# A change to a kernel

A Trainium2 kernel in Tile for eight cores. Each change is traced through the code before it is run; then its result is given, and at the end why.

## The inputs

From the reference program:

~~~python
kernel_name = 'mk_decoder_postln_d1_seqx_r4_0e3bf9'
~~~

The reference program's inputs, by name, type and shape, before any split over the cores:

~~~text
x: bfloat16 [8, 112, 512]
ctx_512: bfloat16 [8, 375, 128]
L0_attn_wq_down: bfloat16 [384, 512]
L0_attn_wq_up: bfloat16 [2048, 384]
L0_attn_wq_rope: bfloat16 [1024, 384]
L0_attn_q_norm_w: bfloat16 [384]
L0_attn_wkv_down: bfloat16 [128, 512]
L0_attn_kv_norm_w: bfloat16 [128]
L0_attn_wkv_up: bfloat16 [4096, 128]
L0_attn_wk_rope: bfloat16 [64, 512]
L0_attn_wo: bfloat16 [512, 2048]
L0_xattn_Wq: bfloat16 [512, 512]
L0_xattn_Wkv_expand: bfloat16 [1024, 128]
L0_xattn_Wout: bfloat16 [512, 512]
L0_ffn_gate_w: bfloat16 [512, 16]
L0_ffn_gate_b: bfloat16 [16]
L0_ffn_ew1: bfloat16 [16, 512, 128]
L0_ffn_eb1: bfloat16 [16, 128]
L0_ffn_ew2: bfloat16 [16, 128, 512]
L0_ffn_eb2: bfloat16 [16, 512]
L0_ffn_sw1: bfloat16 [2, 512, 2048]
L0_ffn_sb1: bfloat16 [2, 2048]
L0_ffn_sw2: bfloat16 [2, 2048, 512]
L0_ffn_sb2: bfloat16 [2, 512]
~~~

## The kernel

This version passes the check below.

~~~python
import contextlib
import math
import ml_dtypes
import numpy as np
import concourse.bass as bass
import concourse.tile as tile
from concourse import mybir
from concourse.libnrt import PhysicalAddress, get_dma_mask_from_physical, logical_to_physical_core_id
BF = mybir.dt.bfloat16
F16 = mybir.dt.float16
F32 = mybir.dt.float32
ACT = mybir.ActivationFunctionType
ALU = mybir.AluOpType
AX = mybir.AxisListType
POOL = mybir.EngineType.Pool
T = 112
D = 512
ALL = ("core_a", "core_b", "hbm")
QUAD = ("core_b", "hbm")
NEG = -1.0e30
ARMS = 512
def input_shard_spec():
    return {
        "x": (ALL, None, None),
        "ctx_512": (ALL, None, None),
        "L0_attn_wq_up": (QUAD, None),
        "L0_attn_wq_rope": (QUAD, None),
        "L0_attn_wkv_up": (QUAD, None),
        "L0_attn_wo": (None, QUAD),
        "L0_xattn_Wq": (QUAD, None),
        "L0_xattn_Wkv_expand": (QUAD, None),
        "L0_xattn_Wout": (None, QUAD),
    }
def _consts():
    bf = ml_dtypes.bfloat16
    c = np.zeros((128, 128 + T), np.float32)
    c[:, :128] = np.eye(128)
    q = np.arange(T)
    c[:T, 128:240] = np.where(q[None, :] > q[:, None], NEG, 0.0)
    inv = 1.0 / 10000.0 ** (np.arange(0, 64, 2, dtype=np.float64) / 64)
    fr = np.outer(np.arange(T), inv)
    rope = np.zeros((128, 2 * T + 96), np.float32)
    ct, sn = np.cos(fr).T, np.sin(fr).T
    for h in range(2):
        for two in range(2):
            rows = slice(64 * two + 32 * h, 64 * two + 32 * h + 32)
            rope[rows, 0:T] = ct
            rope[rows, T : 2 * T] = sn if two else -sn
    rope[:T, 2 * T : 2 * T + 32] = np.cos(fr)
    rope[:T, 2 * T + 32 : 2 * T + 64] = -np.sin(fr)
    rope[:T, 2 * T + 64 : 2 * T + 96] = np.sin(fr)
    return c.astype(bf), rope
def _peers(arm):
    base = arm.logical - arm.logical % 8
    out = []
    for r in range(8):
        pa = PhysicalAddress.from_phys(logical_to_physical_core_id(base + r, arm.node_id_4, trn_type="TRN2"))
        out.append((pa, get_dma_mask_from_physical(arm.pa.phys, pa.phys)))
    return out
def kernel(tc, ins, outs):
    nc = tc.nc
    out = outs[0]
    I = {k.replace("L0_", ""): v for k, v in ins.items()}
    V, S, P, G = nc.vector, nc.scalar, nc.tensor, nc.gpsimd
    carr, rarr = _consts()
    cdram = nc.inline_tensor(carr, name="kconst")
    rdram = nc.inline_tensor(rarr, name="krope")
    with contextlib.ExitStack() as st:
        pool = st.enter_context(tc.tile_pool(name="sb", bufs=1))
        ov = st.enter_context(tc.tile_pool(name="ov", bufs=1))
        wk = st.enter_context(tc.tile_pool(name="wk", bufs=2))
        pmm = st.enter_context(tc.tile_pool(name="pmm", bufs=5, space=bass.MemoryType.PSUM))
        ptp = st.enter_context(tc.tile_pool(name="ptp", bufs=2, space=bass.MemoryType.PSUM))
        pac = st.enter_context(tc.tile_pool(name="pac", bufs=1, space=bass.MemoryType.PSUM))
        def sb(shape, name, dt=BF):
            return pool.tile(shape, dt, name=name)
        def mm_t():
            return pmm.tile([128, 512], F32, name="mmp", tag="mm")
        def tp_t(dt=BF):
            return ptp.tile([128, 512 if dt == F32 else 1024], dt, name="tpp", tag="tp")
        S.preload_act_table_set("natural_log_exp_and_others")
        every = [sb([T, 4, D], f"every{h}") for h in range(2)]
        st.enter_context(tc.manual_schedule(engines={mybir.EngineType.SP}))
        con = sb([128, 240], "con")
        rope = sb([128, 2 * T + 96], "rope", F32)
        xs = sb([T, D], "xs")
        wqd = ov.tile([128, 3, 512], BF, name="wqd", offset=32768)
        wkd = ov.tile([128, 2, 512], BF, name="wkd", offset=35840)
        nwb = sb([T, 512], "nwb")
        ctx = sb([T, 128], "ctx")
        gw = sb([128, 4, 16], "gw")
        gb = sb([T, 16], "gb")
        bia = sb([48, 128], "bia")
        b2 = sb([18, 512], "b2")
        sw1 = [sb([128, 4, 1024], f"sw1_{q}") for q in range(4)]
        ew1 = [sb([128, 8, 512], f"ew1_{q}") for q in range(2)]
        sw2 = [sb([128, 8, 512], f"sw2_{q}") for q in range(2)]
        def part(t, lo, n, k):
            return t[:].rearrange("p a b -> p (a b)")[:, lo : lo + n].rearrange("p (k c) -> p k c", k=k)
        wqu = part(sw1[0], 0, 1536, 4)
        wkvu = part(sw1[0], 1536, 1024, 8)
        wqr = part(sw1[0], 2560, 768, 2)
        wos = part(sw1[1], 0, 2048, 4)
        mineC = part(sw1[1], 2048, 1280, 1)[:, 0, :].bitcast(F16)
        xwq = part(sw1[2], 0, 512, 4)
        xwo = part(sw1[2], 512, 512, 4)
        xwkv = part(sw1[2], 1024, 256, 2)
        def load_sw1(q):
            src = I["ffn_sw1"][q // 2, :, (q % 2) * 1024 : (q % 2 + 1) * 1024].rearrange("(p k) h -> p k h", k=4)
            nc.sync.dma_start(sw1[q][:], src)
        def load_sw2(q):
            src = I["ffn_sw2"][q // 2, (q % 2) * 1024 : (q % 2 + 1) * 1024, :].rearrange("(j p) d -> p j d", p=128)
            nc.sync.dma_start(sw2[q][:], src)
        nc.sync.dma_start(con[:], cdram[:, :])
        nc.scalar.dma_start(xs[:], I["x"][0, :, :])
        nc.sync.dma_start(wqr, I["attn_wq_rope"].rearrange("(h p) c -> p h c", p=128))
        nc.scalar.dma_start(wqd[:], I["attn_wq_down"].rearrange("(j p) d -> p j d", p=128))
        nc.sync.dma_start(wqu, I["attn_wq_up"].rearrange("(h p) c -> p h c", p=128))
        nc.sync.dma_start(wkvu, I["attn_wkv_up"].rearrange("(h p) c -> p h c", p=128))
        nc.sync.dma_start(wkd[:, 0, :], I["attn_wkv_down"][:, :])
        nc.sync.dma_start(wkd[0:64, 1, :], I["attn_wk_rope"][:, :])
        nc.sync.dma_start(rope[:], rdram[:, :])
        nc.sync.dma_start(nwb[:, 0:384], I["attn_q_norm_w"].rearrange("(o e) -> o e", o=1).broadcast_to([T, 384]))
        nc.sync.dma_start(nwb[:, 384:512], I["attn_kv_norm_w"].rearrange("(o e) -> o e", o=1).broadcast_to([T, 128]))
        nc.sync.dma_start(wos, I["attn_wo"].rearrange("(j p) c -> p j c", p=128))
        nc.sync.dma_start(xwq, I["xattn_Wq"].rearrange("p (k c) -> p k c", k=4))
        nc.sync.dma_start(xwkv, I["xattn_Wkv_expand"].rearrange("(k p) c -> p k c", p=128))
        nc.sync.dma_start(xwo, I["xattn_Wout"].rearrange("(k p) c -> p k c", p=128))
        nc.sync.dma_start(ctx[:], I["ctx_512"][0, 0:T, :])
        nc.sync.dma_start(bia[0:32, :], I["ffn_sb1"].rearrange("s (j p) -> (s j) p", p=128))
        nc.sync.dma_start(bia[32:48, :], I["ffn_eb1"][:, :])
        nc.sync.dma_start(gw[:], I["ffn_gate_w"].rearrange("(p k) e -> p k e", k=4))
        nc.sync.dma_start(gb[:], I["ffn_gate_b"].rearrange("(o e) -> o e", o=1).broadcast_to([T, 16]))
        nc.sync.dma_start(b2[0:16, :], I["ffn_eb2"][:, :])
        nc.sync.dma_start(b2[16:18, :], I["ffn_sb2"][:, :])
        ident = con[:, 0:128]
        mask = con[0:T, 128:240]
        cosT = rope[:, 0:T]
        sinT = rope[:, T : 2 * T]
        cosN = rope[0:T, 2 * T : 2 * T + 32]
        sinN = rope[0:T, 2 * T + 32 : 2 * T + 96]
        def const(name, val):
            t = sb([128, 1], name, F32)
            V.memset(t[:], val)
            return t
        eps6 = const("eps6", 1e-6)
        eps5 = const("eps5", 1e-5)
        lsc = const("lsc", -0.5 * math.log(192.0))
        krr = sb([T, 4, 2, 2, 32], "krr", F16)
        V.memset(krr[:], 0.0)
        kbd = sb([128, 4, 4, T], "kbd", F16)
        V.memset(kbd[:], 0.0)
        vpad = sb([T, 4, 4, 128], "vpad", F16)
        V.memset(vpad[:], 0.0)
        comb = sb([T, 18], "comb")
        V.memset(comb[:], 1.0)
        id16 = sb([128, 128], "id16", F16)
        V.tensor_copy(id16[:], ident)
        a1 = [sb([128, 2, 3, 192], "a1_0", F16), sb([128, 3, 1152], "a1_r", F16)]
        a2 = [ov.tile([128, 2048], F16, name="a2_0", offset=0), ov.tile([128, 3, 2048], F16, name="a2_r", offset=4096)]
        bo = [ov.tile([128, 2048], F16, name="bo_0", offset=16384), ov.tile([128, 3, 2048], F16, name="bo_r", offset=20480)]
        agC = sb([128, 4, 1280], "agC", F16)
        x3 = sb([T, D], "x3")
        def rope_w(s):
            return a1[0][:] if s == 0 else a1[1][:, s - 1, :].rearrange("p (c ch f) -> p c ch f", c=2, ch=3)
        def abs_w(s):
            return a2[0][:] if s == 0 else a2[1][:, s - 1, :]
        def out_w(s):
            return bo[0][:] if s == 0 else bo[1][:, s - 1, :]
        with tc.collective(
            replica_groups=[list(range(8))], shared_outs=[a1[1][:], a2[1][:], bo[1][:], agC[:], every[0][:], every[1][:]], sems=6
        ) as cc:
            def gather(dst, src, k, own):
                for arm in tc.SwitchCoreId([POOL], n=ARMS):
                    peers = _peers(arm)
                    me = arm.logical % 8
                    first = me - me % 4
                    pieces = []
                    for i in range(0 if own else 1, 4):
                        r = first + (me + i) % 4
                        slot = me % 4 if own else (me - r) % 4 - 1
                        pa = peers[r][0]
                        pieces.append(([src], [bass.Dst(dst[:, slot, :], rid=pa.rid, pnc=pa.pnc, write_sem=cc.sems[k].sem)]))
                    cc.remote_dma_fused(
                        [bass.RemoteDMATransfer(dma_engine_mask=0xFFFF, pieces=pieces, alu_op=bass.HOSTGEN_ALU_COPY)]
                    )
                cc.wait_inc(cc.sems[k], 64 if own else 48, acquire=[dst])
            tp = tp_t()
            for c in range(2):
                for ch in range(3):
                    P.transpose(tp[:, (c * 3 + ch) * 128 : (c * 3 + ch + 1) * 128], wqr[:, c, ch * 128 : (ch + 1) * 128], ident)
            tv = tp[:, 0:768].rearrange("p (ch hi two) -> p ch two hi", ch=6, two=2)
            av = a1[0][:].rearrange("p c ch f -> p (c ch) f")
            V.tensor_copy(av[:, :, 0:128].rearrange("p ch (two hi) -> p ch two hi", two=2), tv)
            V.tensor_copy(av[:, :, 128:192], tv[:, :, 0, :])
            gather(a1[1][:], a1[0][:].rearrange("p c ch f -> p (c ch f)"), 0, False)
            tp = tp_t()
            for k in range(4):
                P.transpose(tp[:, k * T : (k + 1) * T], xs[:, k * 128 : (k + 1) * 128], ident[0:T, 0:T])
            xT = sb([128, 4, T], "xT")
            V.tensor_copy(xT[:].rearrange("p k t -> p (k t)"), tp[:, 0 : 4 * T])
            for ch in range(3):
                pa = mm_t()
                for hh in range(4):
                    P.matmul(
                        pa[:, hh * 128 : hh * 128 + 128],
                        wqu[:, hh, ch * 128 : (ch + 1) * 128],
                        wkvu[:, 2 * hh, :],
                        start=True,
                        stop=True,
                    )
                (S.copy if ch == 1 else V.tensor_copy)(a2[0][:, ch * 512 : (ch + 1) * 512], pa[:, :])
            tp = tp_t()
            for hh in range(4):
                P.transpose(tp[:, hh * 128 : (hh + 1) * 128], wkvu[:, 2 * hh + 1, :], ident)
            S.copy(a2[0][:, 1536:2048], tp[:, 0:512])
            gather(a2[1][:], a2[0][:], 1, False)
            load_sw1(0)
            wdT = ov.tile([128, 4, 576], BF, name="wdT", offset=37888)
            ps = mm_t()
            ps2 = mm_t()
            for j in range(5):
                tp = tp_t()
                n = 64 if j == 4 else 128
                for k in range(4):
                    src = wqd[:, j, k * 128 : (k + 1) * 128] if j < 3 else wkd[0:n, j - 3, k * 128 : (k + 1) * 128]
                    P.transpose(tp[:, k * 128 : k * 128 + n], src, ident[0:n, 0:n])
                tv = tp[:, 0:512].rearrange("p (k n) -> p k n", k=4)
                if j == 4:
                    V.tensor_copy(
                        wdT[:, :, 512:576].rearrange("p k (two i) -> p k two i", two=2),
                        tv[:, :, 0:64].rearrange("p k (i two) -> p k two i", two=2),
                    )
                else:
                    (S.copy if j % 2 else V.tensor_copy)(wdT[:, :, j * 128 : (j + 1) * 128], tv)
            for k in range(4):
                P.matmul(ps[0:T, :], xT[:, k, :], wdT[:, k, 0:512], start=(k == 0), stop=(k == 3))
            for k in range(4):
                P.matmul(ps2[0:T, 0:64], xT[:, k, :], wdT[:, k, 512:576], start=(k == 0), stop=(k == 3))
            junk = sb([T, 512], "junk")
            ss = sb([T, 2], "ss", F32)
            S.activation(junk[:, 0:384], ps[0:T, 0:384], ACT.Square, scale=1.0 / math.sqrt(384.0), accum_out=ss[:, 0:1])
            S.activation(junk[:, 384:512], ps[0:T, 384:512], ACT.Square, scale=1.0 / math.sqrt(128.0), accum_out=ss[:, 1:2])
            lg = sb([T, 2], "lg", F32)
            S.activation(lg[:], ss[:], ACT.Ln, bias=eps6[0:T, :])
            rst = sb([T, 2], "rst", F32)
            S.activation(rst[:, 0:1], lg[:, 0:1], ACT.Exp, scale=-0.5, bias=lsc[0:T, :])
            S.activation(rst[:, 1:2], lg[:, 1:2], ACT.Exp, scale=-0.5)
            k1 = sb([T, 2, 32], "k1", F32)
            k2 = sb([T, 2, 32], "k2", F32)
            V.tensor_mul(k1[:], ps2[0:T, 0:64].rearrange("p (two i) -> p two i", two=2), cosN.unsqueeze(1).broadcast_to([T, 2, 32]))
            V.tensor_mul(k2[:, 0, :], ps2[0:T, 32:64], sinN[:, 0:32])
            V.tensor_mul(k2[:, 1, :], ps2[0:T, 0:32], sinN[:, 32:64])
            V.tensor_add(k1[:], k1[:], k2[:])
            qn = sb([T, 384], "qn", F16)
            kvn = sb([T, 128], "kvn", F16)
            V.scalar_tensor_tensor(qn[:], ps[0:T, 0:384], rst[:, 0:1], nwb[:, 0:384], ALU.mult, ALU.mult)
            V.scalar_tensor_tensor(kvn[:], ps[0:T, 384:512], rst[:, 1:2], nwb[:, 384:512], ALU.mult, ALU.mult)
            for h in range(2):
                V.tensor_copy(krr[:, h, :, h, :], k1[:])
            for h in range(2):
                V.tensor_sub(krr[:, 2 + h, :, h, :], k1[:], krr[:, h, :, h, :])
            qcT = sb([128, 3, T], "qcT", F16)
            kvcT = sb([128, T], "kvcT", F16)
            kpad = sb([128, 4, T], "kpad", F16)
            tp = tp_t(F16)
            for j in range(3):
                P.transpose(tp[:, j * T : (j + 1) * T], qn[:, j * 128 : (j + 1) * 128], id16[0:T, 0:T])
            P.transpose(tp[:, 3 * T : 4 * T], kvn[:], id16[0:T, 0:T])
            for v in range(4):
                P.transpose(
                    tp[:, (4 + v) * T : (5 + v) * T], krr[:, v].rearrange("p a b c -> p (a b c)"), id16[0:T, 0:T]
                )
            V.tensor_copy(qcT[:].rearrange("p k t -> p (k t)"), tp[:, 0 : 3 * T])
            S.copy(kvcT[:], tp[:, 3 * T : 4 * T])
            S.copy(kpad[:].rearrange("p k t -> p (k t)"), tp[:, 4 * T : 8 * T])
            for hf in range(2):
                tp = tp_t()
                for hh in range(2):
                    for j in range(4):
                        P.transpose(
                            tp[:, hh * 512 + j * 128 : hh * 512 + (j + 1) * 128],
                            wos[:, j, (2 * hf + hh) * 128 : (2 * hf + hh + 1) * 128],
                            ident,
                        )
                (S.copy if hf else V.tensor_copy)(bo[0][:, hf * 1024 : (hf + 1) * 1024], tp[:])
            gather(bo[1][:], bo[0][:], 2, False)
            tp = tp_t()
            for k in range(4):
                P.transpose(tp[:, k * 128 : (k + 1) * 128], xwq[:, k, :], ident)
                P.transpose(tp[:, 512 + k * 128 : 640 + k * 128], xwo[:, k, :], ident)
            S.copy(mineC[:, 0:512], tp[:, 0:512])
            V.tensor_copy(mineC[:, 512:1024], tp[:, 512:1024])
            tp = tp_t()
            for k in range(2):
                P.transpose(tp[:, k * 128 : (k + 1) * 128], xwkv[:, k, :], ident)
            S.copy(mineC[:, 1024:1280], tp[:, 0:256])
            gather(agC[:], mineC, 3, True)
            load_sw1(1)
            load_sw2(0)
            load_sw2(1)
            load_sw1(2)
            load_sw1(3)
            tp = tp_t()
            P.transpose(tp[:, 0:T], ctx[:], ident[0:T, 0:T])
            P.transpose(tp[:, 128:176], bia[:], ident[0:48, 0:48])
            ctxT = sb([128, T], "ctxT")
            S.copy(ctxT[:], tp[:, 0:T])
            b1 = sb([128, 48], "b1", F32)
            V.tensor_copy(b1[:], tp[:, 128:176])
            maskb = mask.unsqueeze(1).broadcast_to([T, 4, T])
            qaT = sb([128, 16, T], "qaT", F16)
            qhi = sb([128, 8, T], "qhi", F16)
            qlo = sb([128, 8, T], "qlo", F16)
            vv = sb([T, 16, 128], "vv", F16)
            y = pac.tile([128, 512], F32, name="y", tag="acc")
            tiles = {}
            def f2(ap):
                return ap.rearrange("p a b -> p (a b)")
            def vproj(g):
                ps = mm_t()
                P.matmul(ps[0:T, :], kvcT[:], abs_w(g)[:, 1536:2048], start=True, stop=True)
                (S.copy if g % 2 else V.tensor_copy)(f2(vv[:, 4 * g : 4 * g + 4, :]), ps[0:T, :])
            def queries(g):
                ps = mm_t()
                for sw in range(2):
                    for c in range(2):
                        for ch in range(3):
                            P.matmul(
                                ps[:, (2 * sw + c) * T : (2 * sw + c + 1) * T],
                                rope_w(g)[:, c, ch, 64 * sw : 64 * sw + 128],
                                qcT[:, ch, :],
                                start=(ch == 0),
                                stop=(ch == 2),
                            )
                t1 = wk.tile([128, 2, T], F32, name="t1")
                t2 = wk.tile([128, 2, T], F32, name="t2")
                V.tensor_mul(t1[:], ps[:, 0 : 2 * T].rearrange("p (c t) -> p c t", c=2), cosT.unsqueeze(1).broadcast_to([128, 2, T]))
                V.tensor_mul(
                    t2[:], ps[:, 2 * T : 4 * T].rearrange("p (c t) -> p c t", c=2), sinT.unsqueeze(1).broadcast_to([128, 2, T])
                )
                V.tensor_add(f2(t1[:]), f2(t1[:]), f2(t2[:]))
                S.copy(f2(qhi[:, 2 * g : 2 * g + 2, :]), f2(t1[:]))
                tiles["t1", g] = t1
                ps = mm_t()
                for j in range(4):
                    for ch in range(3):
                        P.matmul(
                            ps[:, j * T : (j + 1) * T],
                            abs_w(g)[:, ch * 512 + j * 128 : ch * 512 + (j + 1) * 128],
                            qcT[:, ch, :],
                            start=(ch == 0),
                            stop=(ch == 2),
                        )
                S.copy(f2(qaT[:, 4 * g : 4 * g + 4, :]), ps[:, 0 : 4 * T])
            def scores(g):
                V.tensor_sub(f2(qlo[:, 2 * g : 2 * g + 2, :]), f2(tiles["t1", g][:]), f2(qhi[:, 2 * g : 2 * g + 2, :]))
                ps = mm_t()
                P.matmul(ps[0:T, 0 : 4 * T], ident[0:T, 0:T], maskb, start=True, stop=False)
                for j in range(4):
                    P.matmul(ps[0:T, j * T : (j + 1) * T], qaT[:, 4 * g + j, :], kvcT[:], start=False, stop=False)
                for c in range(2):
                    o = ps[0:T, 2 * c * T : 2 * (c + 1) * T]
                    P.matmul(o, qhi[:, 2 * g + c, :], kpad[:, 0:2, :], start=False, stop=False)
                    P.matmul(o, qhi[:, 2 * g + c, :], kpad[:, 2:4, :], start=False, stop=False)
                    P.matmul(o, qlo[:, 2 * g + c, :], kpad[:, 0:2, :], start=False, stop=(c == 1))
                tiles["s", g] = ps
            def softmax(g):
                ps = tiles["s", g]
                nm = wk.tile([T, 4], F32, name="nm")
                V.tensor_reduce(
                    nm[:], ps[0:T, 0 : 4 * T].rearrange("p (j k) -> p j k", j=4), AX.X, ALU.max, negate=True
                )
                p = wk.tile([T, 4, T], F16, name="p")
                z = wk.tile([T, 4], F32, name="z")
                for j in range(4):
                    S.activation(
                        p[:, j, :], ps[0:T, j * T : (j + 1) * T], ACT.Exp, bias=nm[:, j : j + 1], accum_out=z[:, j : j + 1]
                    )
                tiles["p", g] = (p, z)
            def transp(g):
                p, z = tiles["p", g]
                rz = wk.tile([T, 4], F32, name="rz")
                V.reciprocal(rz[:], z[:])
                pn = wk.tile([T, 4, T], F16, name="pn")
                tp = tp_t(F16)
                for j in range(4):
                    V.tensor_scalar_mul(pn[:, j, :], p[:, j, :], rz[:, j : j + 1])
                    P.transpose(tp[0:T, j * T : (j + 1) * T], pn[:, j, :], id16[0:T, 0:T])
                pT = wk.tile([T, 4, T], F16, name="pT")
                V.tensor_copy(f2(pT[:]), tp[0:T, 0 : 4 * T])
                tiles["pT", g] = pT
            def pv(g):
                pT = tiles["pT", g]
                po = mm_t()
                for j in range(4):
                    P.matmul(po[:, j * T : (j + 1) * T], vv[:, 4 * g + j, :], pT[:, j, :], start=True, stop=True)
                oT = wk.tile([128, 4, T], F16, name="oT")
                S.copy(f2(oT[:]), po[:, 0 : 4 * T])
                tiles["o", g] = oT
            def oproj(g):
                if g == 0:
                    P.matmul(y[0:T, :], ident[0:T, 0:T], xs[:], start=True, stop=False)
                for j in range(4):
                    h = 4 * g + j
                    P.matmul(
                        y[0:T, :],
                        tiles["o", g][:, j, :],
                        out_w(g)[:, j * 512 : (j + 1) * 512],
                        start=False,
                        stop=(h == 15),
                    )
            def run(stages, n, extra):
                for step in range(n + len(stages) - 1):
                    for k in reversed(range(len(stages))):
                        if 0 <= step - k < n:
                            stages[k](step - k)
                    for fn in extra.get(step, ()):
                        fn()
            ew2 = []
            def load_ew2():
                for q in range(2):
                    t = ov.tile([128, 8, 512], BF, name=f"ew2_{q}", offset=8192 * q)
                    nc.sync.dma_start(t[:], I["ffn_ew2"][q * 8 : (q + 1) * 8].rearrange("e p d -> p e d"))
                    ew2.append(t)
            def xkeys():
                ps = mm_t()
                for c in range(4):
                    P.matmul(
                        ps[:, c * T : (c + 1) * T],
                        agC[:, c // 2, 1024 + (c % 2) * 128 : 1152 + (c % 2) * 128],
                        ctxT[:],
                        start=True,
                        stop=True,
                    )
                for j in range(4):
                    src = ps[32 * j : 32 * j + 32, 0 : 4 * T].rearrange("p (c k) -> p c k", c=4)
                    (S.copy if j % 2 else V.tensor_copy)(kbd[32 * j : 32 * j + 32, :, j, :], src)
            def xvals():
                ps = mm_t()
                P.matmul(ps[0:T, :], ctxT[:], agC[:, 2:4, 1024:1280], start=True, stop=True)
                vsrc = ps[0:T, :].rearrange("p (c j d) -> p c j d", c=4, j=4)
                for j in range(4):
                    (S.copy if j % 2 else V.tensor_copy)(vpad[:, :, j, 32 * j : 32 * j + 32], vsrc[:, :, j, :])
            run(
                [queries, scores, softmax, transp, pv, oproj],
                4,
                {
                    1: [lambda: vproj(0), lambda: vproj(1)],
                    2: [lambda: vproj(2), lambda: vproj(3)],
                    6: [xkeys],
                    7: [xvals],
                },
            )
            for q in range(2, 4):
                t = ov.tile([128, 8, 512], BF, name=f"sw2_{q}", offset=8192 * q)
                sw2.append(t)
                load_sw2(q)
            for q in range(2):
                nc.sync.dma_start(
                    ew1[q][:], I["ffn_ew1"][q * 8 : (q + 1) * 8].rearrange("e (p k) h -> p e (k h)", k=4)
                )
            load_ew2()
            def layernorm(yps, nm):
                st6 = sb([T, 6], "st" + nm, F32)
                V.bn_stats(st6[:], yps)
                mv = sb([T, 2], "mv" + nm, F32)
                V.bn_aggr(mv[:], st6[:])
                l = sb([T, 1], "l" + nm, F32)
                S.activation(l[:], mv[:, 1:2], ACT.Ln, bias=eps5[0:T, :])
                rs = sb([T, 1], "rs" + nm, F32)
                S.activation(rs[:], l[:], ACT.Exp, scale=-0.5)
                return mv[:, 0:1], rs
            def norm_hi(yps, nm):
                mu, rs = layernorm(yps, nm)
                hl = sb([T, 2, D], "hl" + nm, F16)
                V.tensor_scalar(hl[:, 0, :], yps, mu, rs[:], ALU.subtract, ALU.mult)
                nmr = sb([T, 1], "nmr" + nm, F32)
                V.scalar_tensor_tensor(nmr[:], mu, -1.0, rs[:], ALU.mult, ALU.mult)
                x32 = wk.tile([T, D], F32, name="x32", bufs=1)
                S.activation(x32[:], yps, ACT.Identity, bias=nmr[:], scale=rs[:])
                return hl, x32
            hl1, x32 = norm_hi(y[0:T, :], "1")
            tp = tp_t(F16)
            for k in range(4):
                P.transpose(tp[:, k * T : (k + 1) * T], hl1[:, 0, k * 128 : (k + 1) * 128], id16[0:T, 0:T])
            x1T = sb([128, 4, T], "x1T", F16)
            V.tensor_copy(f2(x1T[:]), tp[:, 0 : 4 * T])
            V.tensor_sub(hl1[:, 1, :], x32[:], hl1[:, 0, :])
            qpT = sb([128, 4, T], "qpT", F16)
            y = pac.tile([128, 512], F32, name="y", tag="acc")
            def xq(c):
                ps = mm_t()
                for k in range(4):
                    P.matmul(
                        ps[:, 0:T],
                        agC[:, c, k * 128 : (k + 1) * 128],
                        x1T[:, k, :],
                        start=(k == 0),
                        stop=(k == 3),
                    )
                V.tensor_scalar_mul(qpT[:, c, :], ps[:, 0:T], 1.0 / math.sqrt(32.0))
            def xscores(c):
                ps = mm_t()
                P.matmul(ps[0:T, 0 : 4 * T], ident[0:T, 0:T], maskb, start=True, stop=False)
                P.matmul(ps[0:T, 0 : 4 * T], qpT[:, c, :], kbd[:, c], start=False, stop=True)
                tiles["s", c] = ps
            def xpv(c):
                pT = tiles["pT", c]
                po = mm_t()
                for j in range(4):
                    P.matmul(po[:, 0:T], vpad[:, c, j, :], pT[:, j, :], start=(j == 0), stop=(j == 3))
                oT = wk.tile([128, T], F16, name="oTx")
                V.tensor_copy(oT[:], po[:, 0:T])
                tiles["o", c] = oT
            def xout(c):
                if c == 0:
                    for e in range(2):
                        P.matmul(y[0:T, :], id16[0:T, 0:T], hl1[:, e, :], start=(e == 0), stop=False)
                P.matmul(
                    y[0:T, :],
                    tiles["o", c][:],
                    agC[:, c, 512:1024],
                    start=False,
                    stop=(c == 3),
                )
            run([xq, xscores, softmax, transp, xpv, xout], 4, {})
            hl2, x32 = norm_hi(y[0:T, :], "2")
            x2T = sb([128, 8, T], "x2T", F16)
            x2v = hl2[:].rearrange("t e (p k) -> t e k p", k=4)
            def x2_transposes(e):
                tp = tp_t(F16)
                for k in range(4):
                    P.transpose(tp[:, k * T : (k + 1) * T], x2v[:, e, k, :], id16[0:T, 0:T])
                V.tensor_copy(f2(x2T[:, 4 * e : 4 * e + 4, :]), tp[:, 0 : 4 * T])
            y = pac.tile([128, 512], F32, name="y", tag="acc")
            hps = {}
            hTs = {}
            def w1(g):
                ps = mm_t()
                for j in range(4):
                    n = 4 * g + j
                    for k in range(4):
                        if n < 32:
                            w = sw1[n // 8][:, k, (n % 8) * 128 : (n % 8) * 128 + 128]
                        else:
                            w = ew1[(n - 32) // 8][:, (n - 32) % 8, k * 128 : (k + 1) * 128]
                        P.matmul(ps[:, j * T : (j + 1) * T], w, x2T[:, k, :], start=(k == 0), stop=(k == 3))
                hps[g] = ps
            def gelu(g):
                hT = ov.tile([128, 4, T], BF, name="hT", bufs=4, offset=32768)
                for j in range(4):
                    n = 4 * g + j
                    S.activation(hT[:, j, :], hps[g][:, j * T : (j + 1) * T], ACT.Gelu, bias=b1[:, n : n + 1])
                if g >= 8:
                    hg = ov.tile([128, 4, T], BF, name="hG", bufs=4, offset=36352)
                    V.tensor_mul(hg[:], hT[:], cb[:, 4 * (g - 8) : 4 * (g - 8) + 4, :])
                    hT = hg
                hTs[g] = hT
            def w2(g):
                for j in range(4):
                    n = 4 * g + j
                    w = sw2[n // 8][:, n % 8, :] if n < 32 else ew2[(n - 32) // 8][:, (n - 32) % 8, :]
                    P.matmul(y[0:T, :], hTs[g][:, j, :], w, start=False, stop=(n == 47))
            x2_transposes(0)
            w1(0)
            V.tensor_sub(hl2[:, 1, :], x32[:], hl2[:, 0, :])
            x2_transposes(1)
            ps = tp_t(F32)
            for k in range(8):
                P.matmul(ps[0:T, 0:16], x2T[:, k, :], gw[:, k % 4, :], start=(k == 0), stop=(k == 7))
            w1(1)
            w1(2)
            gl = sb([T, 16], "gl", F32)
            V.tensor_add(gl[:], ps[0:T, 0:16], gb[:])
            top = sb([T, 8], "top", F32)
            V.max(top[:], gl[:])
            ntop = sb([T, 1], "ntop", F32)
            V.tensor_scalar_mul(ntop[:], top[:, 0:1], -1.0)
            ge = sb([T, 16], "ge", F32)
            gs = sb([T, 1], "gs", F32)
            S.activation(ge[:], gl[:], ACT.Exp, bias=ntop[:], accum_out=gs[:])
            gr = sb([T, 1], "gr", F32)
            V.reciprocal(gr[:], gs[:])
            gm = sb([T, 16], "gm", F32)
            V.tensor_scalar(gm[:], gl[:], top[:, 1:2], gr[:], ALU.is_ge, ALU.mult)
            V.tensor_mul(comb[:, 0:16], gm[:], ge[:])
            for e in range(2):
                P.matmul(y[0:T, :], id16[0:T, 0:T], hl2[:, e, :], start=(e == 0), stop=False)
            w1(3)
            gelu(0)
            tp = tp_t()
            P.transpose(tp[0:18, 0:T], comb[:], ident[0:T, 0:T])
            cT = sb([18, T], "cT")
            V.tensor_copy(cT[:], tp[0:18, 0:T])
            gelu(1)
            P.matmul(y[0:T, :], cT[:], b2[:], start=False, stop=False)
            cb = ov.tile([128, 16, T], BF, name="cb", offset=39936)
            def bcast(g):
                ps = tp_t(F32)
                for j in range(4):
                    e = 4 * g + j
                    P.matmul(
                        ps[:, j * T : (j + 1) * T], ident[0:18, e : e + 1].broadcast_to([18, 128]), cT[:], start=True, stop=True
                    )
                V.tensor_copy(f2(cb[:, 4 * g : 4 * g + 4, :]), ps[:, 0 : 4 * T])
            for g in range(4, 12):
                w1(g)
                gelu(g - 2)
                if g < 8:
                    bcast(g - 4)
                w2(g - 4)
            gelu(10)
            w2(8)
            gelu(11)
            S.preload_act_table_set("natural_log_exp_and_others")
            for g in range(9, 12):
                w2(g)
            mu, rs = layernorm(y[0:T, :], "3")
            V.tensor_scalar(x3[:], y[0:T, :], mu, rs[:], ALU.subtract, ALU.mult)
            for arm in tc.SwitchCoreId([POOL, mybir.EngineType.SP], n=ARMS):
                pa, m = _peers(arm)[0]
                me = arm.logical % 8
                cc.remote_dma_fused(
                    [
                        bass.RemoteDMATransfer(
                            dma_engine_mask=m,
                            srcs=[x3[:]],
                            dsts=[bass.Dst(every[me // 4][:, me % 4, :], rid=pa.rid, pnc=pa.pnc, write_sem=cc.sems[4 + me // 4].sem)],
                            alu_op=bass.HOSTGEN_ALU_COPY,
                        )
                    ]
                )
                if me == 0:
                    for half, inc in ((0, 64), (1, 32)):
                        cc.wait_inc(cc.sems[4 + half], inc, acquire=[every[half][:]])
                        nc.sync.dma_start(out[4 * half : 4 * half + 4].rearrange("r t d -> t r d"), every[half][:])
~~~

## The check

Each version is built for the chip and then run in the instruction-level simulator with its race detector on. The run must end, and the outputs must be finite and agree with the reference within bounds. A version can fail by a data race, a semaphore race, a deadlock, NaN or inf, wrong values, a read of memory that it has not written, or a refusal by the build. The simulator fills memory that was never written with NaN and refuses most reads of bytes that still belong to an earlier tile. Tile gives a tile its slot at its first write; tiles of one tag take their slots in the order in which the code first writes them, while other ready work may be reordered; a deadlock over slots is found when the kernel is built.

## Change 1, to the kernel above

~~~diff
--- before.py
+++ after.py
@@ -80,7 +80,7 @@
             return ptp.tile([128, 512 if dt == F32 else 1024], dt, name="tpp", tag="tp")
         S.preload_act_table_set("natural_log_exp_and_others")
         every = [sb([T, 4, D], f"every{h}") for h in range(2)]
-        st.enter_context(tc.manual_schedule(engines={mybir.EngineType.SP}))
+        st.enter_context(tc.manual_schedule(engines={mybir.EngineType.SP, mybir.EngineType.Activation}))
         con = sb([128, 240], "con")
         rope = sb([128, 2 * T + 96], "rope", F32)
         xs = sb([T, D], "xs")
@@ -113,12 +113,12 @@
             nc.sync.dma_start(sw2[q][:], src)
         nc.sync.dma_start(con[:], cdram[:, :])
         nc.scalar.dma_start(xs[:], I["x"][0, :, :])
+        nc.sync.dma_start(wqd[:], I["attn_wq_down"].rearrange("(j p) d -> p j d", p=128))
+        nc.scalar.dma_start(wkd[:, 0, :], I["attn_wkv_down"][:, :])
+        nc.scalar.dma_start(wkd[0:64, 1, :], I["attn_wk_rope"][:, :])
         nc.sync.dma_start(wqr, I["attn_wq_rope"].rearrange("(h p) c -> p h c", p=128))
-        nc.scalar.dma_start(wqd[:], I["attn_wq_down"].rearrange("(j p) d -> p j d", p=128))
         nc.sync.dma_start(wqu, I["attn_wq_up"].rearrange("(h p) c -> p h c", p=128))
         nc.sync.dma_start(wkvu, I["attn_wkv_up"].rearrange("(h p) c -> p h c", p=128))
-        nc.sync.dma_start(wkd[:, 0, :], I["attn_wkv_down"][:, :])
-        nc.sync.dma_start(wkd[0:64, 1, :], I["attn_wk_rope"][:, :])
         nc.sync.dma_start(rope[:], rdram[:, :])
         nc.sync.dma_start(nwb[:, 0:384], I["attn_q_norm_w"].rearrange("(o e) -> o e", o=1).broadcast_to([T, 384]))
         nc.sync.dma_start(nwb[:, 384:512], I["attn_kv_norm_w"].rearrange("(o e) -> o e", o=1).broadcast_to([T, 128]))
@@ -139,6 +139,11 @@
         sinT = rope[:, T : 2 * T]
         cosN = rope[0:T, 2 * T : 2 * T + 32]
         sinN = rope[0:T, 2 * T + 32 : 2 * T + 96]
+        warm = wk.tile([128, 512], BF, name="warm", bufs=1)
+        V.memset(warm[:], 0.0)
+        tp = tp_t(F32)
+        for _ in range(9):
+            P.matmul(tp[:, :], warm[:, 0:128], warm[:], start=True, stop=True)
         def const(name, val):
             t = sb([128, 1], name, F32)
             V.memset(t[:], val)
@@ -148,10 +153,8 @@
         lsc = const("lsc", -0.5 * math.log(192.0))
         krr = sb([T, 4, 2, 2, 32], "krr", F16)
         V.memset(krr[:], 0.0)
-        kbd = sb([128, 4, 4, T], "kbd", F16)
-        V.memset(kbd[:], 0.0)
-        vpad = sb([T, 4, 4, 128], "vpad", F16)
-        V.memset(vpad[:], 0.0)
+        v33 = sb([T, 16, 33], "v33", F16)
+        V.memset(v33[:, :, 32:33], 1.0)
         comb = sb([T, 18], "comb")
         V.memset(comb[:], 1.0)
         id16 = sb([128, 128], "id16", F16)
@@ -170,52 +173,29 @@
         with tc.collective(
             replica_groups=[list(range(8))], shared_outs=[a1[1][:], a2[1][:], bo[1][:], agC[:], every[0][:], every[1][:]], sems=6
         ) as cc:
-            def gather(dst, src, k, own):
+            def exchange(sends):
                 for arm in tc.SwitchCoreId([POOL], n=ARMS):
                     peers = _peers(arm)
                     me = arm.logical % 8
                     first = me - me % 4
-                    pieces = []
-                    for i in range(0 if own else 1, 4):
-                        r = first + (me + i) % 4
-                        slot = me % 4 if own else (me - r) % 4 - 1
-                        pa = peers[r][0]
-                        pieces.append(([src], [bass.Dst(dst[:, slot, :], rid=pa.rid, pnc=pa.pnc, write_sem=cc.sems[k].sem)]))
-                    cc.remote_dma_fused(
-                        [bass.RemoteDMATransfer(dma_engine_mask=0xFFFF, pieces=pieces, alu_op=bass.HOSTGEN_ALU_COPY)]
-                    )
-                cc.wait_inc(cc.sems[k], 64 if own else 48, acquire=[dst])
-            tp = tp_t()
-            for c in range(2):
-                for ch in range(3):
-                    P.transpose(tp[:, (c * 3 + ch) * 128 : (c * 3 + ch + 1) * 128], wqr[:, c, ch * 128 : (ch + 1) * 128], ident)
-            tv = tp[:, 0:768].rearrange("p (ch hi two) -> p ch two hi", ch=6, two=2)
-            av = a1[0][:].rearrange("p c ch f -> p (c ch) f")
-            V.tensor_copy(av[:, :, 0:128].rearrange("p ch (two hi) -> p ch two hi", two=2), tv)
-            V.tensor_copy(av[:, :, 128:192], tv[:, :, 0, :])
-            gather(a1[1][:], a1[0][:].rearrange("p c ch f -> p (c ch f)"), 0, False)
+                    for dst, src, k, own in sends:
+                        pieces = []
+                        for i in range(0 if own else 1, 4):
+                            r = first + (me + i) % 4
+                            slot = me % 4 if own else (me - r) % 4 - 1
+                            pa = peers[r][0]
+                            to = bass.Dst(dst[:, slot, :], rid=pa.rid, pnc=pa.pnc, write_sem=cc.sems[k].sem)
+                            pieces.append(([src], [to]))
+                        cc.remote_dma_fused(
+                            [bass.RemoteDMATransfer(dma_engine_mask=0xFFFF, pieces=pieces, alu_op=bass.HOSTGEN_ALU_COPY)]
+                        )
+                for dst, src, k, own in sends:
+                    cc.wait_inc(cc.sems[k], 64 if own else 48, acquire=[dst])
             tp = tp_t()
             for k in range(4):
                 P.transpose(tp[:, k * T : (k + 1) * T], xs[:, k * 128 : (k + 1) * 128], ident[0:T, 0:T])
             xT = sb([128, 4, T], "xT")
             V.tensor_copy(xT[:].rearrange("p k t -> p (k t)"), tp[:, 0 : 4 * T])
-            for ch in range(3):
-                pa = mm_t()
-                for hh in range(4):
-                    P.matmul(
-                        pa[:, hh * 128 : hh * 128 + 128],
-                        wqu[:, hh, ch * 128 : (ch + 1) * 128],
-                        wkvu[:, 2 * hh, :],
-                        start=True,
-                        stop=True,
-                    )
-                (S.copy if ch == 1 else V.tensor_copy)(a2[0][:, ch * 512 : (ch + 1) * 512], pa[:, :])
-            tp = tp_t()
-            for hh in range(4):
-                P.transpose(tp[:, hh * 128 : (hh + 1) * 128], wkvu[:, 2 * hh + 1, :], ident)
-            S.copy(a2[0][:, 1536:2048], tp[:, 0:512])
-            gather(a2[1][:], a2[0][:], 1, False)
-            load_sw1(0)
             wdT = ov.tile([128, 4, 576], BF, name="wdT", offset=37888)
             ps = mm_t()
             ps2 = mm_t()
@@ -237,6 +217,29 @@
                 P.matmul(ps[0:T, :], xT[:, k, :], wdT[:, k, 0:512], start=(k == 0), stop=(k == 3))
             for k in range(4):
                 P.matmul(ps2[0:T, 0:64], xT[:, k, :], wdT[:, k, 512:576], start=(k == 0), stop=(k == 3))
+            tp = tp_t()
+            for c in range(2):
+                for ch in range(3):
+                    P.transpose(tp[:, (c * 3 + ch) * 128 : (c * 3 + ch + 1) * 128], wqr[:, c, ch * 128 : (ch + 1) * 128], ident)
+            tv = tp[:, 0:768].rearrange("p (ch hi two) -> p ch two hi", ch=6, two=2)
+            av = a1[0][:].rearrange("p c ch f -> p (c ch) f")
+            V.tensor_copy(av[:, :, 0:128].rearrange("p ch (two hi) -> p ch two hi", two=2), tv)
+            V.tensor_copy(av[:, :, 128:192], tv[:, :, 0, :])
+            for ch in range(3):
+                pa = mm_t()
+                for hh in range(4):
+                    P.matmul(
+                        pa[:, hh * 128 : hh * 128 + 128],
+                        wqu[:, hh, ch * 128 : (ch + 1) * 128],
+                        wkvu[:, 2 * hh, :],
+                        start=True,
+                        stop=True,
+                    )
+                (S.copy if ch == 1 else V.tensor_copy)(a2[0][:, ch * 512 : (ch + 1) * 512], pa[:, :])
+            tp = tp_t()
+            for hh in range(4):
+                P.transpose(tp[:, hh * 128 : (hh + 1) * 128], wkvu[:, 2 * hh + 1, :], ident)
+            S.copy(a2[0][:, 1536:2048], tp[:, 0:512])
             junk = sb([T, 512], "junk")
             ss = sb([T, 2], "ss", F32)
             S.activation(junk[:, 0:384], ps[0:T, 0:384], ACT.Square, scale=1.0 / math.sqrt(384.0), accum_out=ss[:, 0:1])
@@ -284,7 +287,6 @@
                             ident,
                         )
                 (S.copy if hf else V.tensor_copy)(bo[0][:, hf * 1024 : (hf + 1) * 1024], tp[:])
-            gather(bo[1][:], bo[0][:], 2, False)
             tp = tp_t()
             for k in range(4):
                 P.transpose(tp[:, k * 128 : (k + 1) * 128], xwq[:, k, :], ident)
@@ -295,7 +297,15 @@
             for k in range(2):
                 P.transpose(tp[:, k * 128 : (k + 1) * 128], xwkv[:, k, :], ident)
             S.copy(mineC[:, 1024:1280], tp[:, 0:256])
-            gather(agC[:], mineC, 3, True)
+            exchange(
+                [
+                    (a1[1][:], a1[0][:].rearrange("p c ch f -> p (c ch f)"), 0, False),
+                    (a2[1][:], a2[0][:], 1, False),
+                    (bo[1][:], bo[0][:], 2, False),
+                    (agC[:], mineC, 3, True),
+                ]
+            )
+            load_sw1(0)
             load_sw1(1)
             load_sw2(0)
             load_sw2(1)
@@ -423,6 +433,7 @@
                     t = ov.tile([128, 8, 512], BF, name=f"ew2_{q}", offset=8192 * q)
                     nc.sync.dma_start(t[:], I["ffn_ew2"][q * 8 : (q + 1) * 8].rearrange("e p d -> p e d"))
                     ew2.append(t)
+            xkT = sb([128, 4, T], "xkT", F16)
             def xkeys():
                 ps = mm_t()
                 for c in range(4):
@@ -433,15 +444,11 @@
                         start=True,
                         stop=True,
                     )
-                for j in range(4):
-                    src = ps[32 * j : 32 * j + 32, 0 : 4 * T].rearrange("p (c k) -> p c k", c=4)
-                    (S.copy if j % 2 else V.tensor_copy)(kbd[32 * j : 32 * j + 32, :, j, :], src)
+                V.tensor_copy(f2(xkT[:]), ps[:, 0 : 4 * T])
             def xvals():
                 ps = mm_t()
                 P.matmul(ps[0:T, :], ctxT[:], agC[:, 2:4, 1024:1280], start=True, stop=True)
-                vsrc = ps[0:T, :].rearrange("p (c j d) -> p c j d", c=4, j=4)
-                for j in range(4):
-                    (S.copy if j % 2 else V.tensor_copy)(vpad[:, :, j, 32 * j : 32 * j + 32], vsrc[:, :, j, :])
+                S.copy(v33[:, :, 0:32], ps[0:T, :].rearrange("p (h d) -> p h d", h=16))
             run(
                 [queries, scores, softmax, transp, pv, oproj],
                 4,
@@ -489,42 +496,66 @@
             V.tensor_sub(hl1[:, 1, :], x32[:], hl1[:, 0, :])
             qpT = sb([128, 4, T], "qpT", F16)
             y = pac.tile([128, 512], F32, name="y", tag="acc")
-            def xq(c):
-                ps = mm_t()
+            for e in range(2):
+                P.matmul(y[0:T, :], id16[0:T, 0:T], hl1[:, e, :], start=(e == 0), stop=False)
+            ps = mm_t()
+            for c in range(4):
                 for k in range(4):
                     P.matmul(
-                        ps[:, 0:T],
+                        ps[:, c * T : (c + 1) * T],
                         agC[:, c, k * 128 : (k + 1) * 128],
                         x1T[:, k, :],
                         start=(k == 0),
                         stop=(k == 3),
                     )
-                V.tensor_scalar_mul(qpT[:, c, :], ps[:, 0:T], 1.0 / math.sqrt(32.0))
-            def xscores(c):
-                ps = mm_t()
+            V.tensor_scalar_mul(f2(qpT[:]), ps[:, 0 : 4 * T], 1.0 / math.sqrt(32.0))
+            for c in range(4):
+                ps = mm_t()
+                tiles["s", c] = ps
                 P.matmul(ps[0:T, 0 : 4 * T], ident[0:T, 0:T], maskb, start=True, stop=False)
-                P.matmul(ps[0:T, 0 : 4 * T], qpT[:, c, :], kbd[:, c], start=False, stop=True)
-                tiles["s", c] = ps
-            def xpv(c):
-                pT = tiles["pT", c]
-                po = mm_t()
-                for j in range(4):
-                    P.matmul(po[:, 0:T], vpad[:, c, j, :], pT[:, j, :], start=(j == 0), stop=(j == 3))
-                oT = wk.tile([128, T], F16, name="oTx")
-                V.tensor_copy(oT[:], po[:, 0:T])
-                tiles["o", c] = oT
-            def xout(c):
-                if c == 0:
-                    for e in range(2):
-                        P.matmul(y[0:T, :], id16[0:T, 0:T], hl1[:, e, :], start=(e == 0), stop=False)
-                P.matmul(
-                    y[0:T, :],
-                    tiles["o", c][:],
-                    agC[:, c, 512:1024],
-                    start=False,
-                    stop=(c == 3),
+            for c in range(4):
+                for j in range(4):
+                    rows = slice(32 * j, 32 * j + 32)
+                    P.matmul(
+                        tiles["s", c][0:T, j * T : (j + 1) * T], qpT[rows, c, :], xkT[rows, c, :], start=False, stop=(j == 3)
+                    )
+            xon = sb([T, 16, 32], "xon", F16)
+            po = None
+            for c in range(4):
+                ps = tiles["s", c]
+                nm = wk.tile([T, 4], F32, name="nm")
+                V.tensor_reduce(
+                    nm[:], ps[0:T, 0 : 4 * T].rearrange("p (j k) -> p j k", j=4), AX.X, ALU.max, negate=True
                 )
-            run([xq, xscores, softmax, transp, xpv, xout], 4, {})
+                p = wk.tile([T, 4, T], F16, name="p")
+                for j in range(4):
+                    S.activation(p[:, j, :], ps[0:T, j * T : (j + 1) * T], ACT.Exp, bias=nm[:, j : j + 1])
+                tp = tp_t(F16)
+                for j in range(4):
+                    P.transpose(tp[0:T, j * T : (j + 1) * T], p[:, j, :], id16[0:T, 0:T])
+                pT = wk.tile([T, 4, T], F16, name="pT")
+                V.tensor_copy(f2(pT[:]), tp[0:T, 0 : 4 * T])
+                if c % 2 == 0:
+                    po = mm_t()
+                pov = po[0:T, 0:264].rearrange("p (h d) -> p h d", h=8)
+                for j in range(4):
+                    P.matmul(pov[:, 4 * (c % 2) + j, :], pT[:, j, :], v33[:, 4 * c + j, :], start=True, stop=True)
+                if c % 2 == 1:
+                    rz = wk.tile([T, 8], F32, name="rzx")
+                    V.reciprocal(rz[:], pov[:, :, 32])
+                    hs = slice(4 * c - 4, 4 * c + 4)
+                    V.tensor_mul(xon[:, hs, :], pov[:, :, 0:32], rz[:].unsqueeze(2).broadcast_to([T, 8, 32]))
+                    tp = tp_t(F16)
+                    for i in range(2):
+                        P.transpose(
+                            tp[:, i * T : (i + 1) * T],
+                            xon[:, 4 * (c - 1 + i) : 4 * (c + i), :].rearrange("p h d -> p (h d)"),
+                            id16[0:T, 0:T],
+                        )
+                    oT = wk.tile([128, 2, T], F16, name="oTx")
+                    V.tensor_copy(f2(oT[:]), tp[:, 0 : 2 * T])
+                    for i in range(2):
+                        P.matmul(y[0:T, :], oT[:, i, :], agC[:, c - 1 + i, 512:1024], start=False, stop=(c == 3 and i == 1))
             hl2, x32 = norm_hi(y[0:T, :], "2")
             x2T = sb([128, 8, T], "x2T", F16)
             x2v = hl2[:].rearrange("t e (p k) -> t e k p", k=4)
~~~

### Trace

1. Hunks in order.
 (a) `manual_schedule` now also pins Activation to code order.
 (b) `wqd` moves to the sync queue and both `wkd` loads to the scalar queue.
 (c) New `warm` (wk, 1 buffer) and nine matmuls into a `tp` slot.
 (d) `kbd` and `vpad` go; `v33` [112,16,33] F16 arrives with its ones column.
 (e) `gather` becomes `exchange`, one switch carrying four sends and then four waits on sems 0 to 3.
 (f) The `wqr`, `wqu` and `wkvu` work moves after the `ps`/`ps2` projections.
 (g) `load_sw1(0)` moves behind the exchange.
 (h) `xkT` and `v33` are filled by single copies.
 (i) Cross attention is unrolled: four score banks, K=32 matmuls, unnormalised `p`, `pov` with 33 columns per head, `xon`, `oT`.

2. Hunk (a). Can the pinned Activation order deadlock over slots? Code order must itself be feasible with 5 mm, 2 tp and 1 acc slots. Preamble: `ps` and `ps2` are held while three `pa` tiles pass, each evacuated at once, so 3 to 5 mm slots are in use. No Activation line waits for a later Activation line: `a2` copies precede the Squares, which read `ps` finished earlier. FFN: w1(0) to w1(3) hold four slots before gelu(0) frees one. Code order is feasible.

3. Hunk (b). Readers of `wqd` and `wkd` are the `wdT` transposes. Row 0:128 of slot 0 and rows 0:64 of slot 1 are both still loaded, and the transpose with `n = 64` reads only 0:64. Dependencies follow the tile, so the queue swap is harmless.

4. Hunk (c). `warm` is memset over all 128x512 before the matmuls read it. Output is [128,512] F32, 2 KiB, one bank. Nobody reads it; the nine writes come from one full row tile, and queue order suffices. The slot is released after the last write, and the next `tp` uses follow.

5. Space: `kbd` (3584 B) and `vpad` (4096 B) leave; `v33` 1056, `xkT` 896, `xon` 1024, `warm` 1024 and small items arrive. The total shrinks.

6. Hunk (e). Run with me=1, own False: i=1,2,3 give r=2,3,0 and slots (1-2)%4-1=2, (1-3)%4-1=1, (1-0)%4-1=0. Each peer gets three incoming transfers, 48; with own, four, 64. Each send has its own semaphore index, so a wait for 48 on sem 0 cannot be met by sem 1. All four sources (`a1[0]`, `a2[0]`, `bo[0]`, `mineC`) are fully written above the call: `a2[0]` 0:1536 by three chunks and 1536:2048 by the copy; `mineC` 0:512, 512:1024, 1024:1280. Sends precede all waits on every core, so no core waits before sending.

7. Hunks (f) and (g). `load_sw1(0)` overwrites `wqu`, `wkvu` and `wqr`; their last readers stand above it in the code. `load_sw1(1)` overwrites `wos` and `mineC`, after the exchange that reads `mineC`; the tracked source read orders it.

8. Hunk (h). `v33[:, :, 32:33]` is memset and `v33[:, :, 0:32]` copied, so 33 of 33 columns are written. Head 4c+j matches the old `(c j d)` layout. `xkT` has all 128 rows and 448 columns written from PSUM by VectorE.

9. Hunk (i), slots. The q projection takes one mm slot, freed by `tensor_scalar_mul`. The scores take four. `po` at c=0 takes the slot of the q projection; at c=2 the second `po` takes a freed one. No cycle.

10. Hunk (i), score matmuls. For each c the bank first receives `ident[0:T, 0:T], maskb, start=True` over columns 0:448 with K=112, setting the bits. Then, in order c=0: j=0,1,2,3, each
 `P.matmul(tiles["s", c][0:T, j * T : (j + 1) * T], qpT[rows, c, :], xkT[rows, c, :], start=False, ...)`.
 `rows` is 0:32, 32:64, 64:96, 96:128: legal start partitions. Both operands start at 32j, so the row tile is 0, 32, 64, 96. Values are right: head j of c uses rows 32j on both sides, and the mask is added through set bits.

11. Question: are those four ordered against each other in PSUM? Outputs are columns 0:112, 112:224, 224:336, 336:448 of one tile, hence one 2 KiB bank, partitions 0:112, all four quadrants. Disjoint columns give no data dependency. All are TensorE, so only the queue stands between them. The Trainium skill's tensor-engine page says matmuls in distinct row groups run concurrently, starting about 4 ns apart, and its PSUM page says different row tiles may not access one bank at the same time: two such writes into one bank and quadrant raise the collision at 4 or more fp32 columns. Here there are 112 columns each.

12. Is there a line that keeps them apart? Consecutive instructions are j=0 and j=1 of the same c; the c loop is outside. No other engine's instruction and no wait lies between them; `qpT` and `xkT` are each ready before the first. Middle trip c=2: again four row tiles into the third bank. Last trip c=3, the same. At the seam c=0,j=3 to c=1,j=0 the bank changes, which does not help inside a c. The scheme with `kbd` avoided this with one K=128 matmul. Tile gives two TensorE instructions queue order only, which does not cover row tiles. The suspicion stands.

13. Remaining places, briefly. In `pov`, head slot (4*(c%2)+j)*33 reaches 264 at most, in one bank. Each `start=True` clears bits only and leaves data, and no later accumulation follows. K is 112 from row 0, so one row tile. `rz` reads [112,8] in PSUM; `V.tensor_mul` has one PSUM input and `rz` in SBUF.

14. Normalisation after PV uses column 32, the sum of the same F16 `p`, at least about 1, so no division by zero. `xon` slices for c=1: 0:4 and 4:8; c=3: 8:12 and 12:16, with `agC` chunks c-1+i matching. `y` starts at e=0 and stops at c=3, i=1, and its bank gets only full row tiles.

15. Weighing. Arithmetic, slots, semaphores and space hold. The one fault found is step 11, met in every cross-attention score group: adjacent row-tiled matmuls share a PSUM bank with nothing to separate them. Whether the detector treats two TensorE writes as a conflict is the remaining doubt. The expected result is a PSUM bank conflict reported as a race.

Verdict before the run: it fails with a data race (chance of passing: 27 in 100).

### Result

The version failed with a data race.

~~~text
concourse.bass_interp.WorkerRaceCondition: Worker process crashed during simulation: 1 (exit code 1), 2 (exit code 1), 3 (exit code 1), 4 (exit code 1), 5 (exit code 1), 6 (exit code 1), 7 (exit code 1), 8 (exit code 1)
Worker 1 raised bass_rust.PsumBankConflict: PSUM bank conflict (core 0): PE WRITE(mmp_2813) and the earlier PE WRITE(mmp_2813) both use PSUM bank 2, partitions 0-31, and nothing orders them: the earlier instruction is PE instruction #648 and engine PE is only synchronized with PE instructions through #638. PSUM collision: two Tensor Engine matmuls from different row tiles (stationary operands at SBUF partitions 0 and 32, tiling mode 32x128) write the same PSUM bank quadrant (partitions 0-111 and 0-111) without ordering. The PE array runs different row tiles of one tiling mode concurrently; on  [cut]
Prior Instruction I-2821 :  PE Matmult out=[dt.float32@mmp_2813_set:[[512, 112], [1, 112]]] in=[dt.float16@xkT_2420_set:[[448, 32], [1, 112]], dt.float16@qpT_2791_set:[[448, 32], [1, 112]]] start_tensor_calc=False stop_tensor_calc=False tile_size=(32, 128) tile_position=(0, 0) ldweights=False  layer=timed_kernel
Current Instruction I-2822 :  PE Matmult out=[dt.float32@mmp_2813_set+112:[[512, 112], [1, 112]]] in=[dt.float16@xkT_2420_set+14336:[[448, 32], [1, 112]], dt.float16@qpT_2791_set+14336:[[448, 32], [1, 112]]] start_tensor_calc=False stop_tensor_calc=False tile_size=(32, 128) tile_position=(32, 0) ldweights=False  layer=timed_kernel
Prior Instruction Traceback:
File "kernel.py", line 519, in kernel
P.matmul(
Current Instruction Traceback:
File "kernel.py", line 519, in kernel
P.matmul
~~~

## Trying a fix

Step 11 found it. The message pairs PE #648 (j=0, stationary at partition 0) with I-2822 (j=1, partition 32, offset +112), both in `mmp_2813`. One bank per j leaves each bank one 32-row tile; the softmax must then read head j from bank j.

~~~diff
--- before.py
+++ after.py
@@ -518,17 +518,19 @@
                     rows = slice(32 * j, 32 * j + 32)
                     P.matmul(
-                        tiles["s", c][0:T, j * T : (j + 1) * T], qpT[rows, c, :], xkT[rows, c, :], start=False, stop=(j == 3)
+                        tiles["s", j][0:T, c * T : (c + 1) * T], qpT[rows, c, :], xkT[rows, c, :], start=False, stop=(c == 3)
                     )
             xon = sb([T, 16, 32], "xon", F16)
             po = None
             for c in range(4):
-                ps = tiles["s", c]
                 nm = wk.tile([T, 4], F32, name="nm")
-                V.tensor_reduce(
-                    nm[:], ps[0:T, 0 : 4 * T].rearrange("p (j k) -> p j k", j=4), AX.X, ALU.max, negate=True
-                )
+                for j in range(4):
+                    V.tensor_reduce(
+                        nm[:, j : j + 1], tiles["s", j][0:T, c * T : (c + 1) * T], AX.X, ALU.max, negate=True
+                    )
                 p = wk.tile([T, 4, T], F16, name="p")
                 for j in range(4):
-                    S.activation(p[:, j, :], ps[0:T, j * T : (j + 1) * T], ACT.Exp, bias=nm[:, j : j + 1])
+                    S.activation(
+                        p[:, j, :], tiles["s", j][0:T, c * T : (c + 1) * T], ACT.Exp, bias=nm[:, j : j + 1]
+                    )
                 tp = tp_t(F16)
                 for j in range(4):
~~~

Each bank now takes the full-height mask matmul and then writes from row tile 32j alone. All four score banks stay held until c=3, so the second `po` needs the slot of the first, which the `V.tensor_mul` at c=1 frees; five slots suffice. VectorE and ScalarE now read one bank for different c, which Tile serializes. Head order is unchanged. A fault later in the program could still show, but the code after cross attention is largely the passing one. Chance of passing: 85 in 100.

The patched version passed the check.

The run confirms that one row tile per score bank removes the conflict and that five mm slots suffice; the patched version was not run on a chip. The patch cures the fault and keeps the K=32 matmuls. It gives up the single four-head `V.tensor_reduce` per c, now four, and the release of a score bank after its own c. The printed code shows no other place to mend. No run tested the other hunks alone.

## Why change 1 failed

The rule, in the message and in the Trainium skill's PSUM page: matmuls of different row tiles of one tiling mode must not write one bank quadrant unordered, and queue order does not count as order between them. On a chip such a pair would be harmed: the PSUM page measured error 1004. Before the change one K=128 matmul per c against the block-diagonal `kbd` kept the scores in a single row tile.

The trace in hindsight. The forecast was right, by the real cause. Steps 10 to 12 decided it, and they hold.

Step 4's "Nobody reads it; the nine writes come from one full row tile" holds, and so does step 14's "its bank gets only full row tiles": the matmuls into that `y` contract 112 rows with `id16[0:T, 0:T]` and 128 with `oT[:, i, :]`, all from partition 0, so each spans all four 32-row strips. The 18-row matmul `cT[:], b2[:]` writes the later `y` of the feed-forward part.

The result settles step 15's doubt whether two TensorE writes are reported. The patched version keeps `exchange`, `v33` and the pinned Activation order, and passed with them in the simulator. Step 9's slot count was made for the failing version; in the patched one all four score banks last until c=3, and the second `po` takes the slot of the first.

To carry over. When matmuls of one tiling mode contract partition slices in different row tiles, as when one full-height matmul is split into slices that start at 0, 32, 64 and 96, check that no two from different row tiles write the same PSUM bank and quadrant without a wait or an explicit drain between them; disjoint columns do not separate them.
